# Re-spacing the layer-0 edge aggregation: uneven spans from group 0, earlier node means, and a one-part-ahead layernorm schedule

A Trainium2 kernel in raw Bass, reviewed for correctness before it was run.

## The reference

~~~python
import numpy as np
import jax
import jax.numpy as jnp
def _softmax(x, axis=-1):
    return jax.nn.softmax(x, axis=axis)
def _gelu(x):
    return jax.nn.gelu(x, approximate=True)
def _silu(x):
    return jax.nn.silu(x)
def _sigmoid(x):
    return jax.nn.sigmoid(x)
def _layernorm(x, axis=-1, eps=1e-05):
    m = jnp.mean(x, axis=axis, keepdims=True)
    v = jnp.var(x, axis=axis, keepdims=True)
    return (x - m) / jnp.sqrt(v + eps)
def _scatter_add(tgt, idx, src, axis=0):
    return tgt.at[idx].add(src)
def _segment_sum(src, seg, n):
    return jax.ops.segment_sum(src, seg, n)
kernel_name = 'mk_gnn_preln_d2_gnn_r8_53ac95'
def setup_inputs(seed: int=0):
    np.random.seed(seed)
    _w = jnp.asarray
    def _rec_inputs():
        import jax
        import jax.numpy as jnp
        _gk = jax.random.key(seed)
        x = -0.0003713 + 1 * jax.random.normal(jax.random.fold_in(_gk, 1), (6250, 256), jnp.float32)
        _s = jax.random.randint(jax.random.fold_in(_gk, 2), (100000,), 0, 6250, jnp.int32)
        _d = jax.random.randint(jax.random.fold_in(_gk, 3), (100000,), 0, 6250, jnp.int32)
        _loop = jnp.arange(6250, dtype=jnp.int32)
        src = jnp.concatenate([_s, _d, _loop])
        dst = jnp.concatenate([_d, _s, _loop])
        _o = jnp.argsort(dst, stable=True)
        src = src[_o]
        dst = dst[_o]
        edge_attr_64 = 0.000189758 + 1.00013 * jax.random.normal(jax.random.fold_in(_gk, 12), (206250, 64), jnp.float32)
        return (x, src, dst, edge_attr_64)
    x, src, dst, edge_attr_64 = _rec_inputs()
    def _L0_gnn_setup():
        import jax, jax.numpy as jnp
        import numpy as np
        N_NODES = 6250
        N_EDGES = 100000
        NODE_DIM = 256
        EDGE_DIM = 64
        HIDDEN = 512
        OUT_DIM = 256
        key = jax.random.key(seed)
        ks = jax.random.split(key, 6)
        node_features = jax.random.normal(ks[0], (N_NODES, NODE_DIM), dtype=jnp.float32)
        edge_index = jax.random.randint(ks[1], (2, N_EDGES), 0, N_NODES, dtype=jnp.int64)
        edge_features = jax.random.normal(ks[2], (N_EDGES, EDGE_DIM), dtype=jnp.float32)
        in_dim = EDGE_DIM + NODE_DIM
        W1 = jax.random.normal(ks[3], (in_dim, HIDDEN), dtype=jnp.float32) * (1.0 / np.sqrt(in_dim))
        b1 = jnp.zeros((HIDDEN,), dtype=jnp.float32)
        W2 = jax.random.normal(ks[4], (HIDDEN, OUT_DIM), dtype=jnp.float32) * (1.0 / np.sqrt(HIDDEN))
        b2 = jnp.zeros((OUT_DIM,), dtype=jnp.float32)
        return {'node_features': node_features, 'edge_index': edge_index, 'edge_features': edge_features, 'W1': W1, 'b1': b1, 'W2': W2, 'b2': b2}
    _L0_gnn_all = _L0_gnn_setup()
    _L0_gnn_in = {k: v for k, v in _L0_gnn_all.items() if k in ('W1', 'b1', 'W2', 'b2')}
    del _L0_gnn_all
    def _L1_gnn_setup():
        import jax, jax.numpy as jnp
        import numpy as np
        N_NODES = 12500
        N_EDGES = 200000
        D_IN = 256
        D_OUT = 256
        key = jax.random.key(seed)
        k1, k2, k3, k4, k5 = jax.random.split(key, 5)
        feat = jax.random.normal(k1, (N_NODES, D_IN), dtype=jnp.float32)
        src = jax.random.randint(k2, (N_EDGES,), 0, N_NODES, dtype=jnp.int32)
        dst = jax.random.randint(k3, (N_EDGES,), 0, N_NODES, dtype=jnp.int32)
        gain = float(np.sqrt(2.0))
        limit = gain * float(np.sqrt(6.0 / (D_IN + D_OUT)))
        w_neigh = jax.random.uniform(k4, (D_OUT, D_IN), minval=-limit, maxval=limit, dtype=jnp.float32)
        w_self = jax.random.uniform(k5, (D_OUT, D_IN), minval=-limit, maxval=limit, dtype=jnp.float32)
        b_self = jnp.zeros((D_OUT,), dtype=jnp.float32)
        return {'feat': feat, 'src': src, 'dst': dst, 'w_neigh': w_neigh, 'w_self': w_self, 'b_self': b_self}
    _L1_gnn_all = _L1_gnn_setup()
    _L1_gnn_in = {k: v for k, v in _L1_gnn_all.items() if k in ('w_neigh', 'w_self', 'b_self')}
    del _L1_gnn_all
    return {'x': x, 'src': src, 'dst': dst, 'edge_attr_64': edge_attr_64, 'L0_gnn_W1': _L0_gnn_in['W1'], 'L0_gnn_b1': _L0_gnn_in['b1'], 'L0_gnn_W2': _L0_gnn_in['W2'], 'L0_gnn_b2': _L0_gnn_in['b2'], 'L1_gnn_w_neigh': _L1_gnn_in['w_neigh'], 'L1_gnn_w_self': _L1_gnn_in['w_self'], 'L1_gnn_b_self': _L1_gnn_in['b_self']}
def reference(x, src, dst, edge_attr_64, L0_gnn_W1, L0_gnn_b1, L0_gnn_W2, L0_gnn_b2, L1_gnn_w_neigh, L1_gnn_w_self, L1_gnn_b_self):
    import jax
    import jax.numpy as jnp
    def _L0_gnn_ref(node_features, edge_index, edge_features, W1, b1, W2, b2):
        import jax, jax.numpy as jnp
        import numpy as np
        N_NODES = 6250
        N_EDGES = 100000
        NODE_DIM = 256
        EDGE_DIM = 64
        HIDDEN = 512
        OUT_DIM = 256
        tgt = edge_index[1]
        agg = jax.ops.segment_sum(edge_features, tgt, num_segments=N_NODES)
        counts = jax.ops.segment_sum(jnp.ones((edge_features.shape[0],), edge_features.dtype), tgt, num_segments=N_NODES)
        agg = agg / jnp.maximum(counts, 1.0)[:, None]
        combined = jnp.concatenate([agg, node_features], axis=1)
        h = jax.nn.relu(combined @ W1 + b1)
        out = h @ W2 + b2
        return out
    def _L1_gnn_ref(feat, src, dst, w_neigh, w_self, b_self):
        import jax, jax.numpy as jnp
        import numpy as np
        N_NODES = 12500
        N_EDGES = 200000
        D_IN = 256
        D_OUT = 256
        n = feat.shape[0]
        summed = jax.ops.segment_sum(feat[src], dst, num_segments=n)
        deg = jax.ops.segment_sum(jnp.ones_like(dst, dtype=feat.dtype), dst, num_segments=n)
        h_neigh_raw = summed / jnp.maximum(deg, 1.0)[:, None]
        h_neigh = h_neigh_raw @ w_neigh.T
        rst = feat @ w_self.T + b_self + h_neigh
        return rst
    edge_index = jnp.stack([src, dst])
    h = jnp.maximum(_layernorm(x, axis=-1), 0.0)
    x = x + _L0_gnn_ref(h, edge_index, edge_attr_64, L0_gnn_W1, L0_gnn_b1, L0_gnn_W2, L0_gnn_b2)
    h = jnp.maximum(_layernorm(x, axis=-1), 0.0)
    x = x + _L1_gnn_ref(h, src, dst, L1_gnn_w_neigh, L1_gnn_w_self, L1_gnn_b_self)
    return x
_drawn_inputs = setup_inputs
def setup_inputs(seed=0):
    import zlib
    import numpy as np
    out = dict(_drawn_inputs(seed))
    spreads = {'L0_gnn_b1': (0.0, 0.1), 'L0_gnn_b2': (0.0, 0.1), 'L1_gnn_b_self': (0.0, 0.1)}
    factors = {}
    for name, (base, spread) in spreads.items():
        noise = np.random.default_rng([zlib.crc32(name.encode()), seed]).standard_normal(out[name].shape)
        drawn = base * np.exp(spread * noise) if base else spread * noise
        out[name] = jnp.asarray(drawn.astype(out[name].dtype))
    for name, factor in factors.items():
        out[name] = (out[name] * factor).astype(out[name].dtype)
    return out
~~~

## The kernel before

This version passed the check below.

Parts that the change does not touch are left out, as marked.

~~~python
from contextlib import ExitStack
import numpy as np
import concourse.bass as bass
from concourse import mybir
from concourse.alu_op_type import AluOpType as ALU
ACT = mybir.ActivationFunctionType
AX = mybir.AxisListType
F32 = mybir.dt.float32
F16 = mybir.dt.float16
BF16 = mybir.dt.bfloat16
I32 = mybir.dt.int32
U32 = mybir.dt.uint32
P = 128
def gnn_kernel(nc, x, src, dst, edges, w1, b1, w2, b2, wneighT, wselfT, bself, out):
    N, D = x.shape
    E, FE = edges.shape
    HID = w1.shape[1]
    DH = D // P
    HB = HID // P
    CH = 8
    GE = CH * P
    G = -(-E // GE)
    GF = G - 1
    REPEATED = GF * GE - (E - GE)
    G0 = min(G, P)
    G1 = G - G0
    T = 2 * (-(-N // (2 * P)))
    NP = T * P
    TF = N // P
    REST = N - TF * P
    TN = TF + 1
    U = T // 2
    WIN = 40
    NW = -(-N // WIN)
    SLOTS = 6
    PARTS = 3
    FULL = G // SLOTS
    TAIL = G - FULL * SLOTS
    LAG = PARTS - 1
    STARTS = 4
    H0 = 2, 2 + U
    XL = 8
    XPARTS = TF // XL
    SPAN = 4
    READY = 15
    FILL = 3
    AHEAD = 1
    WIDEST = float(np.float32(WIN - 1).view(np.uint32))
    EVEN = 64
    BODIES = (FULL - H0[0]) // SPAN
    REMAIN = G - (H0[0] + BODIES * SPAN) * SLOTS
    BESIDE = BODIES
    NEED = -(-4 * P // (SPAN * SLOTS))
    LIMIT = NEED, 4 * P - NEED * (SLOTS * H0[0] + READY - LAG)
    NM = 2 * P
    SL = P
    CB = NP // 2 // P
    CT = P // 2
    KEYS = 2 * TN
    SC = 8
    ST = CT // SC
    BC = SC // 2
    KB = 5
    PAUSES = 2, 4
    GB = 6
    TWICE = 2
    DB = 20
    DT = 2 * DB - TWICE
    GT = TN - DT
    NK = DB // KB
    GW = 32
    GC = 9
    GR = 2 * (P // GW) * GC
    WS = P // GW
    RING = 6
    BW = 7 * SL
    STEPS = DT * ST
    PACE = 7, 5
    LANDED = 3
    TOGETHER = 3
    fetch_step = [k * PACE[1] // PACE[0] for k in range(GT * GC * WS)]
    quad_step, finish = [], []
    for g in range(GT):
        free = (finish[-1] + 1) * ST + 2 if finish else 0
        for c in range(GC):
            quad_step.append(max([fetch_step[(g * GC + c + 1) * WS - 1] + LANDED, free] + [n + 1 for n in quad_step[-1:]]))
        finish.append((quad_step[-1] - 2) // ST + 1)
    sum_step = [quad_step[n - n % TOGETHER + TOGETHER - 1] for n in range(GT * GC)]
    order = []
    for t in range(1, DT + 1):
        order.append(t - 1)
        order += [DT + g for g in range(GT) if finish[g] == t]
    place = {t: m for m, t in enumerate(order)}
    KEY0 = U // 2 - NK
    NOKEY = 1024.0
    SCALE = 2048.0
    EPS = 1e-5
    assert 0 < TAIL < SLOTS and G1 < P and FULL > H0[1] and U % SPAN == 1 and U % 2 == 1
    assert TF % XL == 0 and XPARTS * SPAN == U - 1 and XL == 2 * SPAN and XPARTS == BODIES - 1 and FE == 64 and NP >= N + WIN
    assert finish[-1] < DT - 1 and len(order) == TN and DT + 2 * GB == T and GT <= 2 * GB and GC % TOGETHER == 0 and 2 * TOGETHER <= RING and max(fetch_step) < STEPS - ST and T == TN + 1 and DB % KB == 0 and CB == U and BC * KEYS <= 512
    assert KEY0 == BESIDE + 1 and PAUSES[-1] == KB - 1 and E < 2 ** 24 and GR <= P and GB * GR <= 512
    ctx = ExitStack()
    with ctx:
        def sb(name, shape, dt):
            return ctx.enter_context(nc.sbuf_tensor(name, shape, dt))
        def sem(name):
            return ctx.enter_context(nc.semaphore(name))
        def sems(name, n=2):
            return [sem(f"{name}{q}") for q in range(n)]
        table = nc.dram_tensor("h1_table", (NP, 2 * D), F16).ap()
        xr = sb("xr", [P, T, D], F32)
# ... lines 112 to 114 left out
        sumT = hreg[:, :, :].rearrange("p t d -> p (t d)").rearrange("p (h n) -> p h n", h=DH)
        areg = sb("areg", [P, NP], F32)
        acc = areg
        unreached = areg[:, P * TN:P * T]
# ... lines 119 to 226 left out
        cpl = [ctx.enter_context(nc.psum_tensor(f"couples{n}", [P, 2, 512], F32)) for n in range(2)]
        bank = [cpl[0][:, 0, :], cpl[0][:, 1, :], cpl[1][:, 0, :], cpl[1][:, 1, :]]
        bank16 = bank[1].bitcast(F16)
        bank += [ctx.enter_context(nc.psum_tensor(f"bank{n}", [P, 512], F32))[:, :] for n in range(4, 8)]
# ... lines 231 to 329 left out
        def edge_rows(g):
            return edges[bass.ds(g * GE, GE), :].rearrange("(p c) f -> p (c f)", c=CH)
        last_edge_rows = edges[E - GE:E, :].rearrange("(p c) f -> p (c f)", c=CH)
        def in_windows(eng):
            eng.wait_ge(s_flag, 1)
            return eng.value_load(flag[0:1, 0:1], min_val=0, max_val=1) < 1
        def in_places(eng):
            eng.wait_ge(s_flag1, 1)
            return eng.value_load(flag[0:1, 1:2], min_val=0, max_val=1) < 1
        def nodes_of(part):
            return part * XL, (part + 1) * XL if part < XPARTS - 1 else T
        def hidden_bank(q, k, own):
            return bank[(4 + q, 4 + q - 2 * k, 4 + k)[own]]
        def later(i):
            return not isinstance(i, int) or i > 0
        def group_at(k, j):
            return H0[0] + SPAN * k + j // SLOTS, j % SLOTS
        def loop(eng, body, first, end, step=1):
            with eng.Fori(first, end, step) as i:
                body(i)
        def load_index_table(sp, into, done, v):
            sp.dma_start(into[0:G0, 0, :], v[0:G0 * GE].rearrange("(g j) -> g j", g=G0)).then_inc(done, 16)
            for lo, hi in ((0, EVEN), (EVEN, G1 - 1)):
                sp.dma_start(into[lo:hi, 1, :], v[(G0 + lo) * GE:(G0 + hi) * GE].rearrange("(g j) -> g j", g=hi - lo)
                             ).then_inc(done, 16)
            sp.dma_start(into[G1 - 1:G1, 1, :], v[E - GE:E].rearrange("(g j) -> g j", g=1)).then_inc(done, 16)
        def transpose_table(pe, into, tab, c):
            for b, m in ((0, G0), (1, G1)):
                ins = pe.transpose(into[:, b * P:b * P + m],
                                   tab[0:m, b, :].rearrange("g (p c) -> g c p", c=CH)[:, c, :], ident[0:m, 0:m])
            return ins
        def mask_repeated(pool, v):
            return pool.affine_select(out=v, in_=v, compare_op=ALU.is_ge, fill=-NOKEY * 8, base=-REPEATED,
                                      pattern=[[1, CH]] + [[0, 2]] * (len(v.shape) - 2), channel_multiplier=CH)
        def tile_pairs(v, g):
            return v[:, bass.ds(g, 1), :, :].rearrange("p a c d -> p (a c) d")
        def tile_of(v, t):
            return v[:, bass.ds(t, 1), :].rearrange("p a d -> p (a d)")
        block = ctx.enter_context(nc.Block())
        @block.sync
        def _(sp):
            load_index_table(sp, rawi, s_raw, dst)
            def load(i, q, rows_of=None):
                if later(i):
                    sp.wait_ge(s_esum[q], i)
                sp.dma_start(edg[:, q, :, :].rearrange("p c f -> p (c f)"),
                             edge_rows(SLOTS * i + q) if rows_of is None else rows_of).then_inc(s_edges[q], 16)
            for q in range(SLOTS):
                load(0, q)
            def load_x(part):
                t = part * XL
                sp.dma_start(xr[:, t:t + XL, :],
                             x[t * P:(t + XL) * P, :].rearrange("(t p) d -> p t d", p=P)).then_inc(s_x[part], 16)
                if part == XPARTS - 1:
                    sp.dma_start(xr[0:REST, TF, :], x[TF * P:N, :]).then_inc(s_x[part], 16)
            def load_weights():
                sp.dma_start(b2bc[:, :], b2.rearrange("(a n) -> a n", a=1).broadcast_to([P, D])).then_inc(s_w, 16)
                for q in range(2):
                    sp.dma_start(w1a[q * FE:(q + 1) * FE, :], w1[0:FE, :]).then_inc(s_w, 16)
                sp.dma_start(w1b[:, :, :], w1[FE:FE + D, :].rearrange("(h p) n -> p h n", p=P)).then_inc(s_w, 16)
                sp.dma_start(w2s[:, :, :], w2.rearrange("(h p) n -> p h n", p=P)).then_inc(s_w, 16)
                with nc.allow_non_contiguous_dma(reason="a bias on the partitions"):
                    sp.dma_start(b1T[:, :], b1.rearrange("(h p) -> p h", p=P)).then_inc(s_w, 16)
            def load_layer1_weights():
                sp.dma_start(bsbc[:, :], bself.rearrange("(a n) -> a n", a=1).broadcast_to([P, D])).then_inc(s_w1, 16)
                sp.dma_start(wns[:, :, :], wneighT.rearrange("(h p) n -> p h n", p=P)).then_inc(s_w1, 16)
                sp.dma_start(wss[:, :, :], wselfT.rearrange("(h p) n -> p h n", p=P)).then_inc(s_w1, 16)
            sp.wait_ge(s_zero, 1)
            load_x(0)
            load_weights()
            with sp.If(in_windows(sp)):
                def load_slots(i):
                    for q in range(SLOTS):
                        load(i, q)
                load_slots(1)
                load_x(AHEAD)
                for part in range(AHEAD + 1, XPARTS):
                    for i in range(SPAN - 1):
                        load_slots((SPAN - 1) * (part - AHEAD - 1) + i + 2)
                    load_x(part)
                loop(sp, load_slots, (SPAN - 1) * (XPARTS - AHEAD - 1) + 2, FULL)
                for q in range(TAIL - 1):
                    load(FULL, q)
                load(FULL, TAIL - 1, last_edge_rows)
            with sp.Else():
                for part in range(AHEAD, XPARTS):
                    load_x(part)
                def load_any(g, rows_of=None):
                    sp.wait_ge(a_group, g)
                    sp.dma_start(edg[:, 0, :, :].rearrange("p c f -> p (c f)"),
                                 edge_rows(g) if rows_of is None else rows_of).then_inc(a_edges, 16)
                loop(sp, load_any, 1, GF)
                load_any(GF, last_edge_rows)
            load_layer1_weights()
# ... lines 424 to 428 left out
            def store_two(i):
                store_h1(i, 0)
                store_h1(i, 1)
            loop(sp, store_two, 0, U // 2)
            store_h1(U // 2, 0)
            with sp.If(in_places(sp)):
# ... lines 435 to 453 left out
        def _(pool):
            pool.memset(xr[:, TF:T, :], 0.0).then_inc(s_zero, 1)
            pool.memset(viol[:, :], 0.0)
            pool.memset(epst[:, :], EPS)
# ... lines 458 to 526 left out
            with pool.Else():
                pool.wait_ge(n_trc, 2 * CH)
                mask_repeated(pool, dstT1[:, GF, :]).then_inc(s_masked, 2)
                def any_group(n):
                    pool.wait_ge(n_table, 16 * U)
                    pool.wait_ge(n_stage, n)
                    for c in range(CH):
                        pool.indirect_dma_start(rows[:, c, :], None, table,
                                                bass.IndirectOffsetOnAxis(ap=stage[:, c:c + 1], axis=0)).then_inc(n_rows, 16)
                loop(pool, any_group, 1, G + 1)
        @block.scalar
        def _(act):
            act.wait_ge(s_zero, 1)
            act.activation(acc[:, :], xr[:, T - 1, 0:1].broadcast_to([P, NP]), ACT.Copy).then_inc(s_clear, 1)
            for c in range(CH):
                act.wait_ge(s_idx_tr, c + 1)
                act.activation(relP[:, :, c, :], bank[c % 2][:, 0:G].unsqueeze(2).broadcast_to([P, G, 2]),
                               ACT.Copy).then_inc(s_idx_act, 1)
            unused = space[:, SLOTS * CH * FE:SLOTS * CH * FE + 8 * D].bitcast(F32).rearrange("p (q n) -> p q n", q=8)
            def passes(part):
                lo, hi = nodes_of(part)
                act.wait_ge(s_x[part], 32 if part == XPARTS - 1 else 16)
                for t in range(lo, hi):
                    if t % 8 == 0:
# ... lines 551 to 554 left out
                act.drain()
                for t in range(lo, hi):
                    if t % 8 == 0 and t > lo:
                        act.drain()
                    act.activation(unused[:, t % 8, :], xr[:, t, :], ACT.Square, bias=ln0[:, 1, t:t + 1], scale=1.0,
                                   accum_out=ln0[:, 2, t:t + 1])
            def roots(part):
                lo, hi = nodes_of(part)
                act.drain()
                act.activation(ln0[:, 3, lo:hi], ln0[:, 2, lo:hi], ACT.Sqrt, bias=epst[:, 0:1],
                               scale=1.0 / D).then_inc(s_sd0, 1)
            act.wait_ge(s_viol, 1)
            for part in range(2):
                passes(part)
                roots(part)
            def hidden(i, k, own=0):
                for q in range(1 if own == 2 else 2):
                    if k == 0 and later(i):
                        act.wait_ge(s_outp[q], i)
                    act.wait_ge(s_hidp[q], 2 * i + k + 1)
                    for b in range(2):
                        ins = act.activation(hids[:, q, 2 * k + b, :], hidden_bank(q, k, own)[:, b * NM:(b + 1) * NM],
                                             ACT.Relu, bias=b1T[:, 2 * k + b:2 * k + b + 1])
                    ins.then_inc(s_hids[q], 1)
            def sd_of(i, q):
                act.wait_ge(s_var1[q], i + 1)
                act.activation(sd[:, q, :], ve[:, q, :], ACT.Sqrt).then_inc(s_sd1[q], 1)
# ... lines 582 to 603 left out
            def rest():
# ... lines 605 to 685 left out
                with act.Else():
# ... lines 687 to 699 left out
                    self_part(0)
                    loop(act, self_part, 1, TN)
                    def any_src(g):
                        if later(g):
                            act.wait_ge(n_group, g)
                        act.activation(stage[:, :], tile_of(srcT, g), ACT.Copy).then_inc(n_stage, 1)
                    any_src(0)
                    loop(act, any_src, 1, G)
                    act.wait_ge(n_done, 1)
                    def copy_sums(t):
                        if later(t):
                            act.wait_ge(n_neighp, t)
                        act.activation(hids[:, 0, 0, :].rearrange("p (h n) -> p h n", h=DH),
                                       sumT[:, :, bass.ds(t * P, P)], ACT.Copy).then_inc(n_sumc, 1)
                    copy_sums(0)
                    loop(act, copy_sums, 1, TN)
            with act.If(in_windows(act)):
                def span(k):
                    begun, due = k >= 1, k >= 2
                    us = [u for u in range(SPAN * k, SPAN * (k + 1)) if u < U]
                    def to_transpose(n):
                        if n < len(us):
                            h0(us[n])
                    def transposed(n):
                        if n < len(us):
                            copy_h0(us[n])
                    if k < XPARTS:
                        act.wait_ge(s_ln0, k + 1)
                    if due:
                        h1(k - 2, 0)
                    to_transpose(0)
                    if begun:
                        hidden(k - 1, 0)
                    if due:
                        sd_of(k - 2, 1)
                    transposed(0)
                    to_transpose(1)
                    if due:
                        h1(k - 2, 1)
                    if begun:
                        hidden(k - 1, 1)
                    transposed(1)
                    to_transpose(2)
                    if k + 2 < XPARTS:
                        passes(k + 2)
                    transposed(2)
                    to_transpose(3)
                    if k + 2 < XPARTS:
                        roots(k + 2)
                    if begun:
                        sd_of(k - 1, 0)
                    transposed(3)
                for k in range(BODIES + 1):
                    span(k)
                rest()
            with act.Else():
                for part in range(2, XPARTS):
                    passes(part)
                    roots(part)
                for c in range(CH):
                    act.wait_ge(a_tr, c + 1)
                    act.activation(dstT0[:, :, c], bank[c % 2][:, 0:G], ACT.Copy).then_inc(a_trc, 1)
                def both_h0(u):
                    h0(u)
                    copy_h0(u)
                act.wait_ge(s_ln0, XPARTS)
                both_h0(0)
                loop(act, both_h0, 1, U)
                def any_layer0(i):
                    hidden(i, 0)
# ... lines 770 to 774 left out
                any_layer0(0)
                loop(act, any_layer0, 1, BESIDE - 1)
                hidden(BESIDE - 1, 0)
                hidden(BESIDE - 1, 1)
# ... lines 779 to 781 left out
        def _(pe):
            pe.wait_ge(s_const, 1)
            pe.wait_ge(s_rel, 1)
            for c in range(CH):
# ... lines 786 to 788 left out
                if c == CH - 2:
# ... lines 790 to 793 left out
                    pe.transpose(bank[7][0:1, 0:P], viol[:, 0:1], ident[:, :]).then_inc(s_violT, 1)
            def h0tr(u):
                pe.wait_ge(s_h0, 2 * u + 2)
                if later(u):
# ... lines 798 to 812 left out
            def hidden(i, k, b, q, own=0, beside=False):
                at = (2 * k + b) * P
                if q == 0:
# ... lines 816 to 827 left out
                    if k == 0 and b == 0:
                        pe.wait_ge(s_h0T, 2 * i + len(qs))
                u = 2 * i + q
                into = hidden_bank(q, k, own)[:, b * NM:(b + 1) * NM]
# ... lines 832 to 835 left out
                if b == 1:
                    ins.then_inc(s_hidp[q], 1)
            def outer(i, q, t, half, beside=False):
                if t == 0:
                    if half == 0 and later(i):
                        pe.wait_ge(s_x1[q], i)
                    pe.wait_ge(s_hids[q], 2 * i + 1 + half)
                for b in range(half * HB // 2, (half + 1) * HB // 2):
                    for m in halves_of(beside):
# ... lines 845 to 869 left out
            def rest():
# ... lines 871 to 1022 left out
                with pe.Else():
# ... lines 1024 to 1068 left out
                    neigh(0)
                    loop(pe, neigh, 1, TN)
            with pe.If(in_windows(pe)):
                def halves(before, q):
                    both = [(g, c) for g, c in ((before, CH // 2), (q, 0)) if g is not None]
                    for c in range(CH // 2):
                        for g, c0 in both:
                            lo = FE * (g % 2)
                            pe.matmul(bank[g % PARTS][lo:lo + FE, 0:WIN], edg[:, g, c0 + c, :], oneh[:, g % PARTS, c0 + c, :],
                                      start=(c0 + c == 0), stop=(c0 + c == CH - 1))
                    for c in range(CH // 2):
                        for g, c0 in reversed(both):
                            lo = FE * (1 - g % 2)
                            ins = pe.matmul(bank[g % PARTS][lo:lo + FE, 0:WIN], ones_top, oneh_top[:, g % PARTS, c0 + c, :],
                                            start=(c0 + c == 0), stop=(c0 + c == CH - 1))
                    if before is not None:
                        ins.then_inc(s_esum[before], 1)
                def group(i, q):
                    pe.wait_ge(s_edges[q], 16 * (i + 1))
                    pe.wait_ge(s_oneh[q], i + 1)
                    if q >= PARTS:
                        pe.wait_ge(s_added[q - PARTS], i + 1)
                    elif later(i):
                        pe.wait_ge(s_added[q - PARTS], i)
                    else:
                        pe.wait_ge(s_idx_act, CH)
                    halves((q - 1) % SLOTS if later(i) or q > 0 else None, q)
                def filler():
                    for n in range(FILL):
                        for m in halves_of(True):
                            pe.matmul(bank[4][m, 0:NM], ones_top, ones_pairs, start=True, stop=True)
                def groups(i):
                    for q in range(SLOTS):
                        group(i, q)
                        filler()
                def span(k, i=None, pairs=SPAN, size=SPAN * SLOTS):
                    for j in range(SPAN * SLOTS):
                        if j < size:
                            group(*group_at(k, j))
                        if i is None:
                            filler()
                        if j == size - 1 < SPAN * SLOTS - 1:
                            halves(group_at(k, j)[1], None)
                        if i is not None and j in parts:
                            part, *which = parts[j]
                            part(i, *which, beside=True)
                        if j % SLOTS == SLOTS - 1 and j // SLOTS < pairs:
                            h0tr(SPAN * k + j // SLOTS)
                        if j == 20 and size < SPAN * SLOTS:
                            complete_counts()
                groups(0)
                loop(pe, groups, 1, H0[0])
                pe.wait_ge(s_w, 6 * 16)
                span(0)
                span(1, 0)
                for k in range(2, XPARTS):
                    span(k, k - 1)
                span(XPARTS, XPARTS - 1, pairs=1)
                span(BODIES, BODIES - 1, pairs=0, size=REMAIN)
                rest()
            with pe.Else():
                pe.wait_ge(s_idx_act, CH)
                pe.wait_ge(a_raw, 1)
                for c in range(CH):
                    if c >= 2:
                        pe.wait_ge(a_trc, c - 1)
                    transpose_table(pe, bank[c % 2], raw, c).then_inc(a_tr, 1)
                pe.wait_ge(a_trc, CH)
                h0tr(0)
                loop(pe, h0tr, 1, U)
                def any_group(g):
                    with pe.Fori(0, NW) as w:
                        if later(g):
                            pe.wait_ge(a_edges, 16 * g)
                        else:
                            pe.wait_ge(s_edges[0], 16)
                        pe.wait_ge(a_oneh, g * NW + w + 1)
                        edge_sums(bank[0], 0).then_inc(a_sum, 1)
                any_group(0)
                loop(pe, any_group, 1, G)
                pe.wait_ge(s_w, 6 * 16)
                def any_layer0(i):
                    for part, *which in parts.values():
                        part(i, *which)
                any_layer0(0)
                loop(pe, any_layer0, 1, BESIDE)
                complete_counts()
                rest()
        @block.vector
        def _(dve):
# ... lines 1159 to 1175 left out
            dve.wait_ge(s_basep, 1)
            dve.tensor_scalar(base[0:1, :], bank[6][0:1, 0:G], 0.0, float(N - 1), ALU.max, ALU.min).then_inc(s_base, 1)
            dve.wait_ge(s_violT, 1)
            dve.tensor_reduce(viol[0:1, 7:8], bank[7][0:1, 0:P], AX.X, ALU.max)
            dve.drain()
            dve.tensor_scalar(flag[0:1, 0:1], viol[0:1, 7:8], 0.0, 1.0, ALU.max, ALU.min).then_inc(s_flag, 1)
            def layernorm0(part):
                lo, hi = nodes_of(part)
                dve.wait_ge(s_sd0, part + 1)
                dve.reciprocal(ln0[:, 4, lo:hi], ln0[:, 3, lo:hi])
                dve.drain()
                dve.tensor_tensor(ln0[:, 5, lo:hi], ln0[:, 4, lo:hi], ln0[:, 1, lo:hi], ALU.mult).then_inc(s_ln0, 1)
            def add_window(into, start, part):
                v = into[..., bass.ds(start, WIN)]
                return dve.tensor_tensor(v, v, part, ALU.add)
            def in_window(o, rel):
                return dve.tensor_tensor(o, iota[:, :].unsqueeze(1).broadcast_to([P, CH, WIN]),
                                         rel.unsqueeze(2).broadcast_to([P, CH, WIN]), ALU.is_equal)
            def inverse(i, q, half):
                v = deg[:, half * P:(half + 1) * P]
                dve.tensor_scalar(v, acc[FE:P, bass.ds((2 * i + q) * NM + half * P, P)], 1.0, None, ALU.max)
                dve.drain()
                dve.reciprocal(v, v)
            def mean_edges(i, q):
                dve.drain()
                if later(i):
                    dve.wait_ge(s_hidp[q], 2 * i)
                dve.tensor_tensor(aggn[q * FE:(q + 1) * FE, q, :], acc[0:FE, bass.ds((2 * i + q) * NM, NM)], deg[:, :],
                                  ALU.mult).then_inc(s_agg[q], 1)
            def add_x(i, q):
                v = xr[:, bass.ds(2 * (2 * i + q), 2), :]
                dve.wait_ge(s_b2, 2 * i + q + 1)
                dve.wait_ge(s_outp[q], i + 1)
                dve.tensor_tensor(v, v, bank[6 + q][:, :].rearrange("p (t d) -> p t d", t=2), ALU.add).then_inc(s_x1[q], 1)
            def stats(i, q):
                dve.drain()
                for t in range(2):
                    dve.bn_stats(st6[:, q, t, :], tile_of(xr, 2 * (2 * i + q) + t))
                dve.drain()
            def variance(i, q):
                dve.drain()
                for t in range(2):
# ... lines 1218 to 1220 left out
            def x1_stats(i, q):
                add_x(i, q)
                stats(i, q)
                variance(i, q)
            def ln1(i, q):
                dve.wait_ge(s_sd1[q], i + 1)
                dve.reciprocal(sd[:, q, :], sd[:, q, :])
                dve.drain()
                dve.tensor_scalar(rsq[:, q, :], sd[:, q, :], SCALE, None, ALU.mult)
                dve.scalar_tensor_tensor(nmq[:, q, :], mv[:, q, :, 0], -SCALE, sd[:, q, :], ALU.mult,
                                         ALU.mult).then_inc(s_ln1[q], 1)
            def low_part(i, q):
                u = 2 * i + q
                dve.wait_ge(s_hi[q], i + 1)
# ... lines 1235 to 1241 left out
            def keys(n):
# ... lines 1243 to 1257 left out
                dve.tensor_reduce(noplace[:, bass.ds(n, 1)], away, AX.X, ALU.add)
                dve.scalar_tensor_tensor(key16[n % 2], key, NOKEY, away, ALU.min, ALU.max).then_inc(s_keys, 1)
            def mean_by(i, q):
                dve.wait_ge(s_invp, i - BESIDE)
                dve.wait_ge(s_hidp[q], 2 * i)
                dve.tensor_tensor(aggn[q * FE:(q + 1) * FE, q, :], acc[0:FE, (2 * i + q) * NM:(2 * i + q + 1) * NM],
                                  bank[0][0:FE, q * NM:(q + 1) * NM], ALU.mult).then_inc(s_agg[q], 1)
            def layer0(i, n=None, means=all_means):
                means(i + 1, 0)
                means(i + 1, 1)
                x1_stats(i, 0)
                x1_stats(i, 1)
                ln1(i, 0)
                ln1(i, 1)
                low_part(i, 0)
                low_part(i, 1)
                if n is not None:
                    keys(n)
            parts = [(0, 2, ln1, 0), (1, 0, inverse, 0, 0), (3, 2, add_x, 1), (4, 2, low_part, 0), (5, 2, stats, 1),
                     (7, 2, variance, 1), (8, 0, inverse, 0, 1), (9, 2, ln1, 1), (10, 0, mean_edges, 0),
                     (12, 2, low_part, 1), (13, 0, inverse, 1, 0), (READY, 0, inverse, 1, 1),
                     (READY + 1, 0, mean_edges, 1), (19, 1, add_x, 0), (20, 1, stats, 0), (22, 1, variance, 0)]
            dve.wait_ge(s_clear, 1)
            dve.wait_ge(s_masked, 1)
            def rest():
                dve.wait_ge(s_cntp, 1)
                dve.tensor_copy(cntN[:, :], bank[3][:, 0:T]).then_inc(s_cnt, 1)
                dve.wait_ge(s_cntT, 1)
                dve.tensor_reduce(tot[:, :], bank[1][0:T, 0:P], AX.X, ALU.add)
                dve.tensor_scalar(invT[:, :], cntN[:, :], 1.0, None, ALU.max)
                dve.drain()
                dve.tensor_scalar(totn[:, :], tiles_near[:, :], tot[:, 0:1], None, ALU.mult)
                dve.tensor_scalar(totb[:, :], tiles_before[:, :], tot[:, 0:1], None, ALU.mult).then_inc(s_totb, 1)
                dve.reciprocal(invT[:, :], invT[:, :]).then_inc(s_inv, 1)
# ... lines 1292 to 1305 left out
                dve.wait_ge(s_startp, 1)
                dve.tensor_scalar(gstart[:, :], bank[1][0:GR, 0:GB], gchunk[:, 2:3], float(E - SL), ALU.add, ALU.min)
                dve.tensor_scalar(gshift[:, :], bank[1][0:GR, 0:GB], gchunk[:, 2:3], float(E - SL), ALU.add, ALU.subtract)
                dve.tensor_scalar(startu[:, :], bank[0][:, 0:DB], float(E - SL), None, ALU.min).then_inc(s_start, 1)
                ln1(BESIDE - 1, 0)
                x1_stats(BESIDE - 1, 1)
# ... lines 1312 to 1473 left out
            with dve.If(in_windows(dve)):
# ... lines 1475 to 1477 left out
                def start_of(i, q):
                    g = SLOTS * i + q
                    if g % STARTS == 0:
                        _, found = nc.values_load_multi_w_load_instructions(
                            base[0:1, g:min(g + STARTS, G)], engines=[dve.engine], min_val=0, max_val=N - 1,
                            skip_runtime_bounds_check_because="they are clamped as they are written")
                        starts.update({g + n: v for n, v in enumerate(found)})
                    return starts.pop(g)
                def add(i, q, start=None):
                    if start is None:
                        start = start_of(i, q)
                    dve.wait_ge(s_esum[q], i + 1)
                    if q > 0:
                        dve.wait_ge(s_added[q - 1], i + 1)
                    elif later(i):
                        dve.wait_ge(s_added[SLOTS - 1], i)
                    sums = bank[q % PARTS][:, 0:WIN]
                    if q % 2 == 0:
                        add_window(acc[:, :], start, sums).then_inc(s_added[q], 1)
                    else:
                        add_window(acc[0:FE, :], start, sums[FE:P, :])
                        add_window(acc[FE:P, :], start, sums[0:FE, :]).then_inc(s_added[q], 1)
                def step(i, q, between=()):
                    prepare(i, q)
                    due = (i, q - LAG) if q >= LAG else (i - 1, q + SLOTS - LAG) if later(i) else None
                    start = due and start_of(*due)
                    for part, *which in between:
                        part(*which)
                    if due:
                        add(*due, start)
                def slots(i):
                    for q in range(SLOTS):
                        step(i, q)
                dve.wait_ge(s_base, 1)
                slots(0)
                layernorm0(0)
                for i in range(1, H0[0]):
                    slots(i)
                def span(k, size=SPAN * SLOTS):
                    for j in range(SPAN * SLOTS):
                        between = [(part, k - back, *which) for at, back, part, *which in parts if at == j and k >= back]
                        if j == 6 and k + 1 < XPARTS:
                            between.append((layernorm0, k + 1))
                        if j < size:
                            step(*group_at(k, j), between)
                        else:
                            for part, *which in between:
                                part(*which)
                for k in range(BODIES):
                    span(k)
                span(BODIES, size=REMAIN)
                for q in range(TAIL - LAG, TAIL):
                    add(FULL, q)
                dve.drain()
                dve.nop().then_inc(s_acc, 1)
                rest()
            with dve.Else():
                for b, m in ((0, G0), (1, G1)):
                    ins = dve.tensor_copy(raw[0:m, b, :], rawi[0:m, b, :])
                ins.then_inc(a_raw, 1)
                dve.wait_ge(s_base, 1)
                for part in range(XPARTS):
                    layernorm0(part)
                dve.wait_ge(s_masked, 2)
                def any_group(g):
                    dve.memset(wstart[:, :], 0.0)
                    dve.drain()
                    with dve.Fori(0, NW) as w:
                        dve.tensor_scalar(relw[:, :], tile_of(dstT0, g), wstart[:, 0:1], None, ALU.subtract)
                        dve.drain()
                        dve.tensor_scalar(wstart[:, :], wstart[:, :], float(WIN), None, ALU.add)
                        in_window(oneh[:, 0, :, :], relw[:, :]).then_inc(a_oneh, 1)
                        dve.wait_ge(a_sum, g * NW + w + 1)
                        add_window(acc[:, :], w * WIN, bank[0][:, 0:WIN])
                        dve.drain()
                    dve.nop().then_inc(a_group, 1)
                any_group(0)
                loop(dve, any_group, 1, G)
                all_means(0, 0)
                all_means(0, 1)
# ... lines 1558 to 1565 left out
_INS = ["x", "src", "dst", "edge_attr_64", "L0_gnn_W1", "L0_gnn_b1", "L0_gnn_W2", "L0_gnn_b2",
        "L1_gnn_w_neigh", "L1_gnn_w_self", "L1_gnn_b_self"]
_TRANSPOSED = ("L1_gnn_w_neigh", "L1_gnn_w_self")
def kernel(**inputs):
# ... lines 1570 to 1575 left out
    for name in _INS:
# ... lines 1577 to 1579 left out
        args.append(nc.dram_tensor(f"in_{name}_dram", a.shape, _mybir.dt.from_np(a.dtype), kind="ExternalInput").ap())
    n, d = inputs["x"].shape
    out = nc.dram_tensor("out_dram", (n, d), _mybir.dt.float32, kind="ExternalOutput").ap()
# ... lines 1583 to 1586 left out
~~~

## The change

The change drops the two warm-up rounds of edge groups that ran before the first span. All 202 groups are divided over eight spans, 24 in the first and 25 or 26 in each of the others, so that h0 transposes and edge means start during the first groups. The slots of the means come from a table, and build-time asserts compare those of the two halves with the guaranteed advance of the window starts (`NEED`, `LIMIT`). The statistics of x are computed one part ahead instead of two, and the second part of x is loaded before the second round of edges.

~~~diff
--- before.py
+++ after.py
@@ -37,22 +37,29 @@
     FULL = G // SLOTS
     TAIL = G - FULL * SLOTS
     LAG = PARTS - 1
     STARTS = 4
-    H0 = 2, 2 + U
     XL = 8
     XPARTS = TF // XL
     SPAN = 4
-    READY = 15
     FILL = 3
     AHEAD = 1
     WIDEST = float(np.float32(WIN - 1).view(np.uint32))
     EVEN = 64
-    BODIES = (FULL - H0[0]) // SPAN
-    REMAIN = G - (H0[0] + BODIES * SPAN) * SLOTS
+    BODIES = XPARTS + 1
     BESIDE = BODIES
-    NEED = -(-4 * P // (SPAN * SLOTS))
-    LIMIT = NEED, 4 * P - NEED * (SLOTS * H0[0] + READY - LAG)
+    BEFORE = SPAN * SLOTS
+    begins = [0] + [BEFORE + (G - BEFORE) * k // BODIES for k in range(BODIES + 1)]
+    sizes = [end - begin for begin, end in zip(begins, begins[1:])]
+    h0_slots = [(9, 14, 19)] + [tuple(SLOTS * n + SLOTS - 1 for n in range(SPAN))] * BODIES
+    h0_pairs = [[u for u in range(SPAN * k - 1, SPAN * k + SPAN - 1) if 0 <= u < U] for k in range(BODIES + 1)]
+    mean_slots = [((8, 11, 12), (16, 20, 21))] + [((1, 8, 10), (13, 15, 16))] * BODIES
+    NEED = 27
+    LIMIT = NEED, -1
+    for k in range(BODIES + 1):
+        for q in range(2):
+            for half in range(2):
+                assert NEED * (begins[k] + mean_slots[k][q][half] - LAG + 1) + LIMIT[1] >= (4 * k + 2 * q + half + 1) * P
     NM = 2 * P
     SL = P
     CB = NP // 2 // P
     CT = P // 2
@@ -94,10 +101,10 @@
     KEY0 = U // 2 - NK
     NOKEY = 1024.0
     SCALE = 2048.0
     EPS = 1e-5
-    assert 0 < TAIL < SLOTS and G1 < P and FULL > H0[1] and U % SPAN == 1 and U % 2 == 1
-    assert TF % XL == 0 and XPARTS * SPAN == U - 1 and XL == 2 * SPAN and XPARTS == BODIES - 1 and FE == 64 and NP >= N + WIN
+    assert 0 < TAIL < SLOTS and G1 < P and U % SPAN == 1 and U % 2 == 1
+    assert TF % XL == 0 and XPARTS * SPAN == U - 1 and XL == 2 * SPAN and sum(map(len, h0_pairs)) == U and min(sizes) >= BEFORE and FE == 64 and NP >= N + WIN
     assert finish[-1] < DT - 1 and len(order) == TN and DT + 2 * GB == T and GT <= 2 * GB and GC % TOGETHER == 0 and 2 * TOGETHER <= RING and max(fetch_step) < STEPS - ST and T == TN + 1 and DB % KB == 0 and CB == U and BC * KEYS <= 512
     assert KEY0 == BESIDE + 1 and PAUSES[-1] == KB - 1 and E < 2 ** 24 and GR <= P and GB * GR <= 512
     ctx = ExitStack()
     with ctx:
@@ -342,9 +349,9 @@
             return bank[(4 + q, 4 + q - 2 * k, 4 + k)[own]]
         def later(i):
             return not isinstance(i, int) or i > 0
         def group_at(k, j):
-            return H0[0] + SPAN * k + j // SLOTS, j % SLOTS
+            return divmod(begins[k] + j, SLOTS)
         def loop(eng, body, first, end, step=1):
             with eng.Fori(first, end, step) as i:
                 body(i)
         def load_index_table(sp, into, done, v):
@@ -400,10 +407,10 @@
             with sp.If(in_windows(sp)):
                 def load_slots(i):
                     for q in range(SLOTS):
                         load(i, q)
+                load_x(AHEAD)
                 load_slots(1)
-                load_x(AHEAD)
                 for part in range(AHEAD + 1, XPARTS):
                     for i in range(SPAN - 1):
                         load_slots((SPAN - 1) * (part - AHEAD - 1) + i + 2)
                     load_x(part)
@@ -563,11 +570,10 @@
                 act.drain()
                 act.activation(ln0[:, 3, lo:hi], ln0[:, 2, lo:hi], ACT.Sqrt, bias=epst[:, 0:1],
                                scale=1.0 / D).then_inc(s_sd0, 1)
             act.wait_ge(s_viol, 1)
-            for part in range(2):
-                passes(part)
-                roots(part)
+            passes(0)
+            roots(0)
             def hidden(i, k, own=0):
                 for q in range(1 if own == 2 else 2):
                     if k == 0 and later(i):
                         act.wait_ge(s_outp[q], i)
@@ -715,46 +721,48 @@
                     loop(act, copy_sums, 1, TN)
             with act.If(in_windows(act)):
                 def span(k):
                     begun, due = k >= 1, k >= 2
-                    us = [u for u in range(SPAN * k, SPAN * (k + 1)) if u < U]
+                    us = h0_pairs[k]
                     def to_transpose(n):
                         if n < len(us):
                             h0(us[n])
                     def transposed(n):
                         if n < len(us):
                             copy_h0(us[n])
-                    if k < XPARTS:
-                        act.wait_ge(s_ln0, k + 1)
+                    if k == 0:
+                        act.wait_ge(s_ln0, 1)
                     if due:
                         h1(k - 2, 0)
                     to_transpose(0)
                     if begun:
                         hidden(k - 1, 0)
                     if due:
                         sd_of(k - 2, 1)
                     transposed(0)
+                    if 0 < k < XPARTS:
+                        act.wait_ge(s_ln0, k + 1)
                     to_transpose(1)
                     if due:
                         h1(k - 2, 1)
                     if begun:
                         hidden(k - 1, 1)
                     transposed(1)
                     to_transpose(2)
-                    if k + 2 < XPARTS:
-                        passes(k + 2)
+                    if k + 1 < XPARTS:
+                        passes(k + 1)
                     transposed(2)
                     to_transpose(3)
-                    if k + 2 < XPARTS:
-                        roots(k + 2)
+                    if k + 1 < XPARTS:
+                        roots(k + 1)
                     if begun:
                         sd_of(k - 1, 0)
                     transposed(3)
                 for k in range(BODIES + 1):
                     span(k)
                 rest()
             with act.Else():
-                for part in range(2, XPARTS):
+                for part in range(1, XPARTS):
                     passes(part)
                     roots(part)
                 for c in range(CH):
                     act.wait_ge(a_tr, c + 1)
@@ -1096,36 +1104,27 @@
                 def filler():
                     for n in range(FILL):
                         for m in halves_of(True):
                             pe.matmul(bank[4][m, 0:NM], ones_top, ones_pairs, start=True, stop=True)
-                def groups(i):
-                    for q in range(SLOTS):
-                        group(i, q)
-                        filler()
-                def span(k, i=None, pairs=SPAN, size=SPAN * SLOTS):
-                    for j in range(SPAN * SLOTS):
-                        if j < size:
-                            group(*group_at(k, j))
+                def span(k, i=None):
+                    for j in range(sizes[k]):
+                        group(*group_at(k, j))
+                        if k == BODIES and j == sizes[k] - 1:
+                            halves(group_at(k, j)[1], None)
                         if i is None:
                             filler()
-                        if j == size - 1 < SPAN * SLOTS - 1:
-                            halves(group_at(k, j)[1], None)
-                        if i is not None and j in parts:
+                        elif j in parts:
                             part, *which = parts[j]
                             part(i, *which, beside=True)
-                        if j % SLOTS == SLOTS - 1 and j // SLOTS < pairs:
-                            h0tr(SPAN * k + j // SLOTS)
-                        if j == 20 and size < SPAN * SLOTS:
+                        if j in h0_slots[k][:len(h0_pairs[k])]:
+                            h0tr(h0_pairs[k][h0_slots[k].index(j)])
+                        if k == BODIES and j == 20:
                             complete_counts()
-                groups(0)
-                loop(pe, groups, 1, H0[0])
+                span(0)
                 pe.wait_ge(s_w, 6 * 16)
-                span(0)
                 span(1, 0)
-                for k in range(2, XPARTS):
+                for k in range(2, BODIES + 1):
                     span(k, k - 1)
-                span(XPARTS, XPARTS - 1, pairs=1)
-                span(BODIES, BODIES - 1, pairs=0, size=REMAIN)
                 rest()
             with pe.Else():
                 pe.wait_ge(s_idx_act, CH)
                 pe.wait_ge(a_raw, 1)
@@ -1272,12 +1271,19 @@
                 low_part(i, 0)
                 low_part(i, 1)
                 if n is not None:
                     keys(n)
-            parts = [(0, 2, ln1, 0), (1, 0, inverse, 0, 0), (3, 2, add_x, 1), (4, 2, low_part, 0), (5, 2, stats, 1),
-                     (7, 2, variance, 1), (8, 0, inverse, 0, 1), (9, 2, ln1, 1), (10, 0, mean_edges, 0),
-                     (12, 2, low_part, 1), (13, 0, inverse, 1, 0), (READY, 0, inverse, 1, 1),
-                     (READY + 1, 0, mean_edges, 1), (19, 1, add_x, 0), (20, 1, stats, 0), (22, 1, variance, 0)]
+            parts = [(0, 2, ln1, 0), (3, 2, add_x, 1), (4, 2, low_part, 0), (5, 2, stats, 1), (7, 2, variance, 1),
+                     (9, 2, ln1, 1), (12, 2, low_part, 1), (19, 1, add_x, 0), (20, 1, stats, 0), (22, 1, variance, 0)]
+            def means_at(k, j):
+                for q in range(2):
+                    first_half, second_half, mean = mean_slots[k][q]
+                    if j == first_half:
+                        yield inverse, k, q, 0
+                    if j == second_half:
+                        yield inverse, k, q, 1
+                    if j == mean:
+                        yield mean_edges, k, q
             dve.wait_ge(s_clear, 1)
             dve.wait_ge(s_masked, 1)
             def rest():
                 dve.wait_ge(s_cntp, 1)
@@ -1508,25 +1514,19 @@
                 def slots(i):
                     for q in range(SLOTS):
                         step(i, q)
                 dve.wait_ge(s_base, 1)
-                slots(0)
-                layernorm0(0)
-                for i in range(1, H0[0]):
-                    slots(i)
-                def span(k, size=SPAN * SLOTS):
-                    for j in range(SPAN * SLOTS):
-                        between = [(part, k - back, *which) for at, back, part, *which in parts if at == j and k >= back]
-                        if j == 6 and k + 1 < XPARTS:
-                            between.append((layernorm0, k + 1))
-                        if j < size:
-                            step(*group_at(k, j), between)
-                        else:
-                            for part, *which in between:
-                                part(*which)
-                for k in range(BODIES):
+                def span(k):
+                    for j in range(sizes[k]):
+                        between = list(means_at(k, j))
+                        between += [(part, k - back, *which) for at, back, part, *which in parts if at == j and k >= back]
+                        if k == 0 and j == SLOTS:
+                            between.append((layernorm0, 0))
+                        if 0 < k < XPARTS and j == 2:
+                            between.append((layernorm0, k))
+                        step(*group_at(k, j), between)
+                for k in range(BODIES + 1):
                     span(k)
-                span(BODIES, size=REMAIN)
                 for q in range(TAIL - LAG, TAIL):
                     add(FULL, q)
                 dve.drain()
                 dve.nop().then_inc(s_acc, 1)
~~~

## The check

The check is the build for the chip, then a run in the instruction-level simulator with its race detector on. The run must end, and the outputs must be finite and agree with the reference within bounds. The ways it can end:

A. it passes
B. a data race: two accesses to the same memory (SBUF, PSUM or DRAM) that nothing orders, a PSUM bank conflict among them
C. a semaphore race: a wait that different increments can meet, or an increment or clear that is not ordered with a wait and can change what the wait sees
D. deadlock or hang: instructions wait on each other for ever, whether the build finds the cycle, the simulator stops, or the run times out
E. NaN or inf turns up in an output or on the way
F. wrong values: finite, but they differ from the reference by more than the check allows
G. a read of memory that was never written or still holds another tile's data, or an access out of bounds
H. the build refuses the kernel: no space, an operand or instruction that the hardware rules do not allow, or a check of the builder such as low-precision accumulation
I. the chip stops the program with an error

## The review, before the run

**Span arithmetic, safe.** G = 202 and BODIES = 7. `begins` is 0, 24, 49, 74, 100, 125, 151, 176, 202, and `sizes` is 24, 25, 25, 26, 25, 26, 25, 26. `h0_pairs` gives 3, 4, 4, 4, 4, 4, 2 and 0 pairs, which is U = 25. The last group is 201 = (33, 3). The closing `halves(..., None)` raises `s_esum[3]`, and the final adds cover (33, 2) and (33, 3).

**Layernorm chain, no cycle found.** ACT runs `roots(k)` in its span k-1. DVE waits for it at slot 2 of span k, and ACT waits for `s_ln0 >= k+1` only before its second pair. Pair 4k-1 belongs to part k-1, which is already normalised.

**SP, safe.** `load_x(2)` follows `load_slots(4)`, which needs group 23 summed. PE signals that at group 24, the first of span 1, and ACT needs the part inside span 1. Later parts have more slack. `load_x(1)` now waits on no edge slot.

**PE, safe.** `s_w` is awaited before `span(1, 0)`, the first span with weight matmuls. Span 0 holds only edge sums, fillers and transposes. Pairs 0 and 1 are transposed there, before hidden(0).

**One-hot and PSUM reuse, safe.** `prepare(g)` comes after `add(g-3)`, which waited for `s_esum`. PE waits for `s_added` of g-3 before reusing a bank.

**Reading `acc` in `inverse`, the least trusted place.** `step` runs `prepare(g)`, then the parts, then `add(g-LAG)`. A part at position g therefore follows the issue of add(g-3). Only adds up to g-4 are known complete, through `dve.wait_ge(s_added[q - 1], i + 1)` in the next add. The first instruction of `inverse` reads `acc[FE:P, ...]`, and its `drain` comes only afterwards. `mean_edges` drains first, so its own read is safe.

Each node has about 33 edges (200000/6250 plus a self loop), so a 1024-edge group starts about 31 nodes after the previous one. The old schedule entered span 0 at group 12. At slot 15 its newest add was group 24, near node 745, while it read below 512. The window in flight was well clear.

The new reads in span 0 are:
- Slot 8 reads nodes 0–127. The newest add is group 5, near 155: clear.
- Slot 11 reads nodes 128–255. The newest add is group 8, which starts at `dst[8192]`, near 248, and writes about 248–287. It overlaps the read by about eight columns on partitions 64–127.
- Slot 16 reads below 384. Group 13 starts near 403: clear.
- Slot 20 reads below 512. Group 17 starts near 527: clear.

From span 1 on, the margin is 40 nodes or more.

At slot 11 the overlap is close to certain. The first 256 nodes hold about 8448 edges with a deviation near 89, so 8192 lies almost three deviations below. No shown line puts a wait on `s_added[2]` or a drain between add(8) and `inverse(0, 0, 1)`. The three hidden lines near `prepare` need none for its own buffers. The Trainium skill's VectorE page says in-order issue does not by itself make a same-engine read after write safe, though one intervening operation hid the effect on silicon. This kernel does not rely on that: `stats` drains for an `add_x` issued a slot or more earlier.

**The asserts miss it.** They use `- LAG + 1`, but the add of g-LAG comes after the parts. Only nodes below the start of group g-LAG are complete, even in program order. The old formula had `READY - LAG`. On this data group 9 starts near 279, so executing in program order gives the right numbers. The exposure is ordering, not arithmetic.

**Guard.** Starts advance about 31 per group against 27, and group 1 needs at least 26, so the fast path should be taken if the hidden test compares starts with `NEED*g + LIMIT[1]`.

**Numerics and layout.** Unchanged.

Chances: A 0.25, B 0.60, C 0.02, D 0.05, E 0.01, F 0.03, G 0.01, H 0.02, I 0.01.

Forecast: B

## The result

The version failed with a data race.

~~~text
RaceCondition: Single-core race (core 0)
READ(areg) without proper synchronization with prior op WRITE(areg) which is DVE instruction #42, but this READ is only synchronized with DVE instructions through #40.
Prior Instruction I-24681 : DVE TensorTensor out=[dt.float32@areg_set:R[DVE_tmp_24684][[6400, 128], [1, 40]]] in=[dt.float32@areg_set:R[DVE_tmp_24684][[6400, 128], [1, 40]], dt.float32@couples1_set:[[1024, 128], [1, 40]]] op=AluOpType.add  update:S[s_added_2]++1
Current Instruction I-24687 : DVE TensorScalarPtr out=[dt.float32@deg_set+128:[[256, 64], [1, 128]]] in=[dt.float32@areg_set+409728:[[6400, 64], [1, 128]], 1] op0=AluOpType.max reverse0=False op1=AluOpType.bypass reverse1=False apply_transpose=False is_tensor_scalar_addr=False is_scalar_tensor_tensor=False is_tensor_tensor_scan=False negate_second_output=False 
~~~

## The repair

A later version passed the same check. Against the failing version:

~~~diff
--- before.py
+++ after.py
@@ -46,25 +46,25 @@
     WIDEST = float(np.float32(WIN - 1).view(np.uint32))
     EVEN = 64
     BODIES = XPARTS + 1
     BESIDE = BODIES
     BEFORE = SPAN * SLOTS
     begins = [0] + [BEFORE + (G - BEFORE) * k // BODIES for k in range(BODIES + 1)]
     sizes = [end - begin for begin, end in zip(begins, begins[1:])]
     h0_slots = [(9, 14, 19)] + [tuple(SLOTS * n + SLOTS - 1 for n in range(SPAN))] * BODIES
     h0_pairs = [[u for u in range(SPAN * k - 1, SPAN * k + SPAN - 1) if 0 <= u < U] for k in range(BODIES + 1)]
-    mean_slots = [((8, 11, 12), (16, 20, 21))] + [((1, 8, 10), (13, 15, 16))] * BODIES
+    mean_slots = [((8, 13, 14), (18, 22, 23)), ((3, 8, 10), (13, 17, 18))] + [((1, 8, 10), (13, 15, 16))] * (BODIES - 1)
     NEED = 27
     LIMIT = NEED, -1
     for k in range(BODIES + 1):
         for q in range(2):
             for half in range(2):
-                assert NEED * (begins[k] + mean_slots[k][q][half] - LAG + 1) + LIMIT[1] >= (4 * k + 2 * q + half + 1) * P
+                assert NEED * (begins[k] + mean_slots[k][q][half] - PARTS) + LIMIT[1] >= (4 * k + 2 * q + half + 1) * P
     NM = 2 * P
     SL = P
     CB = NP // 2 // P
     CT = P // 2
     KEYS = 2 * TN
     SC = 8
     ST = CT // SC
     BC = SC // 2
     KB = 5
~~~

## Which parts matter

Each of these was run through the same check:

- only the part of the repair at lines 55 to 55 (from `mean_slots = [((8, 11, 12), (16, 20, 21))] + [((1, 8, 10), (13, 15, 16`) of the failing version: passed the check
- only the part of the repair at lines 61 to 61 (from `assert NEED * (begins[k] + mean_slots[k][q][half] - LAG + 1) + LIMIT[1`) of the failing version: was refused by the build ("AssertionError:  /   line 1583, in kernel: gnn_kernel(nc, *args, out) /   line 61, in gnn_kernel: assert NEED * (begins[k] + mean_slots[k][q][half] - PARTS) + LIMIT[1] >= (4 * k + 2 * q + half + 1) * P")

## Why

**The two instructions.** The reader in the message takes `areg_set+409728` with a row of 6400. Since 409728 = 64 × 6400 + 128, it starts at partition 64, column 128, and covers 128 columns. Its output is `deg_set+128`. That is `inverse(0, 0, 1)`: the first `tensor_scalar` reads `acc[FE:P, ...]` for nodes 128–255, before the function's `dve.drain()`.

The writer is a 40-column add on all 128 partitions that raises `s_added_2`. It is therefore an even slot, q = 2.

**Order on the engine.** `step` calls `prepare`, then the parts, then `add(*due, start)`, and `due` lies LAG = 2 groups back. The table `((8, 11, 12), (16, 20, 21))` puts this read at slot 11 of span 0, which is group 11. The add of group 9 follows it, so the newest add before it is group 8 = (1, 2), which raises `s_added[2]`.

Group 8's add itself executed `dve.wait_ge(s_added[q - 1], i + 1)`, which covers group 7. The wait that covers group 8 belongs to group 9's add, after the read. No line shown between them waits for group 8's add or drains, hence "only synchronized with DVE instructions through #40" against a write numbered #42.

**The overlap.** With about 33 edges per node, group 8 starts at `dst[8192]`, near node 248. Its window is about 248–287, so about eight of its columns fall in 128–255. The message does not print the start, so the exact width is an estimate.

**Why the build let it through.** The assert credits group 11 - LAG + 1 = 10: 27 × 10 - 1 = 269 ≥ 256. The newest issued add is group 8, for which the guarantee is 27 × 8 - 1 = 215, below 256.

**The repair.** The `mean_slots` line removes the fault, and alone it passed. The read moves to slot 13, where the newest add is group 10. That window starts at 269 or later by the `NEED` bound, so the add in flight writes none of the columns read. All older adds are already covered by the chain of `s_added` waits. This is a cure: the reported add is now ordered before the read, the add in flight is disjoint from it, and nothing is hidden from the detector.

The assert line emits no instruction. Alone it was refused by the build at line 61, because the old slots break the corrected bound `- PARTS`. It guards the table.

The other moved slots are forced by that bound. In span 0, slots 16 and 20 give 350 < 384 and 458 < 512. In span 1, slots 1 and 15 give 593 < 640 and 971 < 1024. The new slots 18, 22, 3 and 17 give 404, 512, 647 and 1025, which all suffice. Three mean slots (12, 21 and span 1's 16) move to stay behind their second halves.

**Not settled.** The run stopped at its first race, so it does not show whether those other slots also raced. By the density estimate they were clear on this data. Moving only slots 11 and 12 to 13 and 14 was not run. The fast-path test that uses `LIMIT` is left out above, so how far the bound covers other inputs is not shown.

## On a chip

Harm is possible but not shown: a stale read would miss group 8's counts for nodes near 248–255 and give wrong edge means without an error. The Trainium skill's VectorE page measured stale same-engine reads with no semaphore between consecutive operations, and found that one intervening operation removed them. `prepare` for group 11 is called between the two here, but its body is left out, and that measurement gives no guarantee for this pair.

## The review in hindsight

The review was right in letter, place and mechanism. The deciding step was placing the parts between `prepare` and the delayed add, so that at slot 11 "The newest add is group 8, which starts at `dst[8192]`, near 248, and writes about 248–287". It also noted that the wait for an add's completion sits in the next add, and that the drain of `inverse` comes after its first read. The message names that same read, columns 128–255 on partitions 64–127, and a write that raises `s_added_2`.

It also found that the asserts use `- LAG + 1` and credit groups not yet added. It gave g-LAG as the bound for program order. The repair subtracts one group more, `- PARTS`, so that the unfenced add is excluded too. That agrees with the review's account of which adds are known complete.

## What to carry to other kernels

When work is moved earlier in a software pipeline, recount at each moved read which accumulate was issued last and which is known complete; the two can differ by one trip on the same engine. A drain after an instruction's read does not order that read after earlier writes, and in-order issue on VectorE is not a fence for the race detector. Where a build-time assert guards a schedule, check that its offset is no looser than the real code order, including the last update still in flight.
